# A change to a kernel

A Trainium2 kernel in raw Bass. Each change is traced through the code before it is run; then its result is given, and at the end why.

## The inputs

From the reference program:

~~~python
kernel_name = 'mk_conv_attn_hybrid_d2_conv_nchw256_r4_57004c'
~~~

The reference program's inputs, by name, type and shape:

~~~text
x: float32 [8, 64, 56, 56]
L0_conv_weight: float32 [64, 576]
L1_attn_Wq: float32 [64, 64]
L1_attn_bq: float32 [64]
L1_attn_Wk: float32 [64, 64]
L1_attn_bk: float32 [64]
L1_attn_Wv: float32 [64, 64]
L1_attn_bv: float32 [64]
L1_ffn_gate_w: float32 [64, 16]
L1_ffn_gate_b: float32 [16]
L1_ffn_w1: float32 [16, 64, 128]
L1_ffn_w2: float32 [16, 64, 128]
L1_ffn_w3: float32 [16, 128, 64]
~~~

## The kernel

This version passes the check below. Parts that the changes do not touch are left out, as marked.

~~~python
import concourse.bass as bass
from concourse import mybir
from contextlib import ExitStack
f32 = mybir.dt.float32
f32r = mybir.dt.float32r
i32 = mybir.dt.int32
u32 = mybir.dt.uint32
ALU = mybir.AluOpType
ACT = mybir.ActivationFunctionType
AX = mybir.AxisListType
BATCHES, CHANNELS, SIDE = 8, 64, 56
TOKENS = SIDE * SIDE
ROWS = 8
CHUNK = ROWS * SIDE
CHUNKS = TOKENS // CHUNK
ALL = BATCHES * CHUNKS
TILE = 112
PER = CHUNK // TILE
TILES = TOKENS // TILE
# ... lines 20 to 22 left out
EXPERTS, HIDDEN, TOP = 16, 128, 2
SLOTS = 128
SORTED_MOST = TOP * TOKENS // SLOTS + EXPERTS - 1
SLICE = -(-SORTED_MOST // CHUNKS)
PAIRS = SLICE // 2
SORTED_TILES = SLICE * CHUNKS
DIGIT = EXPERTS.bit_length() - 1
LAST_PAIRS = -(-(SORTED_MOST - SLICE * (CHUNKS - 1)) // 2)
ALL_PAIRS = PAIRS * (CHUNKS - 1) + LAST_PAIRS
FX_PARTS = ((0, 3), (3, PAIRS))
# ... lines 33 to 53 stand in the diff
GROUP = 4
Z_AFTER = 2
PROBS = 6
SHIFT = 26
# ... lines 58 to 63 stand in the diff
    def __call__(self, instruction, apart=False):
        instruction.then_inc(self.sem, 1)
        self.count += 1
        (wait_apart if apart else type(self.engine).wait_ge)(self.engine, self.sem, ONE + self.start + self.count)
class At:
    def __init__(self, u, c):
        self.u, self.c, self.static = u, c, isinstance(c, int)
        self.n = CHUNKS * u + c
        self.attends = 0 <= u < BATCHES
        self.ahead = self.attends and not (u == BATCHES - 1 and self.static and c == CHUNKS - 1)
# ... lines 74 to 113 stand in the diff
    sorted_x = [scratch(f"sorted_x{p}", (2 * ALL_PAIRS * SLOTS, 2 * CHANNELS)) for p in range(2)]
    sorted_y = [scratch(f"sorted_y{p}", (2 * ALL_PAIRS * SLOTS, CHANNELS)) for p in range(2)]
    kept = scratch("kept", (ALL, TILE, PER * CHANNELS))
    x_v = x.rearrange("b c h w -> b c (h w)")
    out_v = out.rearrange("b c h w -> b c (h w)")
    ctx = ExitStack()
    with ctx:
        def sb(name, shape, dt=f32):
            return ctx.enter_context(nc.sbuf_tensor(name, shape, dt))
# ... lines 123 to 126 left out
        before = sb("before", [TILE, TILE])
# ... lines 128 to 143 left out
        w12 = [sb(f"w12_{part}", [128, EXPERTS, 2 * HIDDEN], f32r) for part in ("hi", "lo")]
        w3s = sb("w3s", [HIDDEN, EXPERTS, CHANNELS])
# ... lines 146 to 151 left out
            sb(f"gn_{n}", [128, 1]) for n in ("mean", "d", "q", "e", "var", "rstd", "bias")]
# ... lines 153 to 174 left out
        xn2 = sb("xn2", [TILE, TILES, 2, CHANNELS], f32r)
# ... lines 176 to 182 left out
        gates = sb("gates", [TILE, 4, 2, TILES])
# ... lines 184 to 198 left out
        slot = sb("slot", [TILE, 4, TOP, TILES], u32)
        fx = sb("fx", [SLOTS, SLICE, 2, CHANNELS])
        fxT = sb("fxT", [128, 2 * SLOTS], f32r)
        th = sb("th", [SLOTS, 2, HIDDEN])
# ... lines 203 to 215 stand in the diff
        ps_m = [pb(f"ps_m{i}", [128, 512]) for i in range(2)]
        ps_o = pb("ps_o", [128, 512])
        ps_x = pb("ps_x", [128, 512])
# ... lines 219 to 221 left out
        names = """weights_in w12_in w_twice wt_done wt_ready aug_link aug_ready qk_prod_done qk_hi_ready qk_ready consts pool_chain
            w12_link w12_ready image_in w3_in x_st_in stats_done gn_link gn_mean_ready gn_mean_done gn_dev_ready gn_var_done
            gn_var_ready gn_rstd_ready gn_scale_ready xh_in xg_ready border_ready
            conv_done xconv_ready tt_done tok_ready ln_link ln_var ln_rstd xn_link xn_ready xt_done
            q_done q_ready k_ready
            qa_ready max_done max_red maxneg_ready shiftT_done shift_ready s_done p_ready pv_done
# ... lines 228 to 235 stand in the diff
        def cols(c):
            return bass.ds(c * CHUNK, CHUNK)
        def tiles(c):
            return bass.ds(c * PER, PER)
# ... lines 240 to 246 left out
        def _(sp):
            sp.wait_ge(started, 1)
# ... lines 249 to 262 left out
            def load_halo(b, c, count):
                wait_apart(sp, s["xconv_ready"], ONE + count)
                for half in range(2):
                    rows = halo(At(b - 1, c), half)
                    first = c * ROWS - 1 + half + rows.start
# ... lines 268 to 270 left out
                for half in range(2):
                    sp.dma_start(x_now[64 * half:64 * half + 64, :],
                                 x_v[b, :, bass.ds(c * CHUNK + half * (CHUNK // 2), CHUNK // 2)]).then_inc(s["xh_in"], 16)
            def load_slice(at, part):
                nxt = At(at.next_u, at.next_c) if at.static else None
                active, b, c, count = (at.active("experts"), at.batch("experts"), at.chunk("experts") + 1, PAIRS) \
                    if nxt is None else \
                    (nxt.active("experts"), nxt.batch("experts"), nxt.chunk("experts"), nxt.pair_count())
# ... lines 279 to 295 stand in the diff
                    wait_apart(sp, s["stats_done"], ONE + n)
# ... lines 297 to 306 stand in the diff
                    sp.dma_start(w3s[:], w3.rearrange("e h c -> h e c")).then_inc(s["w3_in"], 16)
                    load_halo(0, 0, 0)
                if at.u == -1:
                    for pair in [at.c, at.c + 1] if at.static and at.c == CHUNKS - 1 else [at.c]:
                        wait_apart(sp, s["w12_ready"], ONE + pair)
                        for half in range(2):
                            for m, w in enumerate((w1, w2)):
                                sp.dma_start((th, up)[m][64 * half:64 * half + 64],
                                             w[bass.ds(pair * 2, 2)].rearrange("e c h -> c e h")).then_inc(s["w12_in"], 16)
                if at.active("post"):
                    r = at.index("post")
                    wait_apart(sp, s["o_used"], ONE + r + 1)
                    sp.dma_start(kept[bass.ds(r, 1)].rearrange("a p c -> (a p) c"),
                                 t_now[:].rearrange("p a c -> p (a c)")).then_inc(s["t_out_dma"], 16)
                if at.active("pre") and following is not None:
# ... lines 322 to 356 stand in the diff
            chain = Link(pool, s["pool_chain"], 0)
            chain(g.memset(ident[:], 0.0))
            chain(g.affine_select(out=ident[:], in_=ident[:], compare_op=ALU.not_equal, fill=1.0, base=0,
# ... lines 360 to 384 left out
            chain(g.memset(wk_a[:, 0, 0:1], 0.0))
            chain(g.memset(w_out[:], 0.0))
# ... lines 387 to 427 stand in the diff
            def norm2(at):
# ... lines 429 to 437 stand in the diff
            iterations(pool, body)
        @block.scalar
        def _(act):
            a = nc.scalar
            act.wait_ge(started, 1)
            def normed(at):
                n = at.index("pre")
                act.wait_ge(s["gn_scale_ready"], ONE + at.batch("pre") + 1)
# ... lines 446 to 455 left out
                a.activation(tok_held[:], tok[:, tiles(at.c), :], ACT.Copy).then_inc(s["held"], 1)
            def tokens(at):
                n = at.index("pre")
                if at.attends:
                    act.wait_ge(s["held"], ONE + at.n + 1)
# ... lines 461 to 464 left out
            def turned(at):
                n = at.index("pre")
                act.wait_ge(s["xt_done"], ONE + n + 1)
                a.activation(k_a[at.batch("pre") % 2][:, cols(at.c)], ps_y[:, 0:CHUNK], ACT.Copy).then_inc(s["k_ready"], 1)
            def turned2(at):
# ... lines 470 to 473 left out
            def gate_exp(at):
                r = at.index("post")
# ... lines 476 to 483 stand in the diff
            def expert(at, name, pair):
                f = at.pairs_before() + pair
                if name == "fx":
                    act.wait_ge(s["fx_t_done"], ONE + f + 1)
                    act.wait_ge(s["h_done"], ONE + f)
                    a.activation(fxT[:], ps_z[:, 0:2 * SLOTS], ACT.Copy).then_inc(s["fxT_ready"], 1)
# ... lines 490 to 496 stand in the diff
                    act.wait_ge(s["y_done"], ONE + f)
                    a.activation(hidT[:], (ps_z if at.attends else ps_m[0])[:, 0:2 * SLOTS], ACT.Copy).then_inc(s["ht_ready"], 1)
# ... lines 499 to 510 stand in the diff
                    .then_inc(s["qa_ready"], 1)
            def next_shift(n):
                wait_apart(act, s["shiftT_done"], ONE + n + 1)
# ... lines 514 to 519 stand in the diff
                        a.activation(prob[(at.n * TILES + i) % PROBS][:], ps_s[i % 2][0:TILE, 0:CHUNK], ACT.Exp).then_inc(s["p_ready"], 1)
                    if i == Z_AFTER and at.active("post"):
                        act.wait_ge(s["pv_done"], ONE + at.index("post") * TILES + TILES)
                        act.wait_ge(s["outp_done"], ONE + at.index("post"))
                        a.activation(z_s[:], ps_o[:, 0:CHUNK], ACT.Copy).then_inc(s["z_ready"], 1)
# ... lines 525 to 533 stand in the diff
                        next_shift(at.n + 1)
                if at.u == -1 and at.static and at.c == CHUNKS - 1:
                    next_queries(0)
                    next_shift(0)
            iterations(act, body)
        @block.vector
        def _(dve):
# ... lines 541 to 582 left out
            def stats(at):
# ... lines 584 to 624 left out
            def norm1(at):
                n = at.index("pre")
                dve.wait_ge(s["tok_ready"], ONE + n + 1)
                layer_norm(Link(dve, s["ln_link"], n * 5), tok[:, tiles(at.c), :], "ln_var", ln_c, ln_s)
# ... lines 629 to 639 left out
            def next_queries(n):
                dve.wait_ge(s["qa_ready"], ONE + n + 1)
                here = bass.ds(n % 2, 1)
# ... lines 643 to 654 left out
            def attended(at):
# ... lines 656 to 658 left out
                dve.wait_ge(s["held"], ONE + r + 1)
# ... lines 660 to 668 left out
            def norm2(at):
                r = at.index("post")
                dve.wait_ge(s["o_used"], ONE + r + 1)
# ... lines 672 to 679 stand in the diff
                link(v.tensor_tensor(ln2_c[:], ln2_c[:], ln2_s[:, 3, :].unsqueeze(2).to_broadcast([TILE, PER, CHANNELS]),
                                     ALU.mult))
                link(v.tensor_copy(hi, ln2_c[:]))
                v.tensor_tensor(lo, ln2_c[:], hi.bitcast(f32), ALU.subtract).then_inc(s["r_xn_ready"], 1)
            def gate(at):
                r, b, here = at.index("post"), at.batch("post"), tiles(at.chunk("post"))
                dve.wait_ge(s["logit_done"], ONE + r + 1)
                link = Link(dve, s["r_link"], r * 4)
                v.tensor_tensor(logit[:], ps_y[0:TILE, 0:PER * EXPERTS].rearrange("p (t e) -> p t e", e=EXPERTS),
                                gate_bb[:].unsqueeze(1).to_broadcast([TILE, PER, EXPERTS]), ALU.add)\
                    .then_inc(s["logit_used"], 1)
                wait_apart(dve, s["logit_used"], ONE + r + 1)
# ... lines 692 to 704 left out
            def gates_of(at):
                r, b, here = at.index("post"), at.batch("post"), tiles(at.chunk("post"))
# ... lines 707 to 725 left out
                v.tensor_tensor(flat3(upto), flat3(upto), ps_y[0:TILE, 0:EXPERTS * TILES], ALU.add).then_inc(s["rank_ready"], 1)
# ... lines 727 to 759 left out
            route_links = {}
            def expert(at, name, pair):
# ... lines 762 to 794 stand in the diff
                        reduces(at.n + 1, range(done, reach))
                        done = reach
# ... lines 797 to 805 stand in the diff
                        route_pick(b)
                    if routes and i in ROUTE:
                        ROUTE[i](b, link)
                    if i == NEXT_QUERIES and at.ahead:
                        next_queries(at.n + 1)
                    if i == MAX_TO and at.ahead:
                        max_total(at.n + 1)
                assert not routes or link.count == 25, link.count
                if at.u == -1 and at.static and at.c == CHUNKS - 1:
                    next_queries(0)
                    reduces(0, range(TILES))
                    max_total(0)
                    expert_weights(CHUNKS)
            iterations(dve, body)
        @block.tensor
        def _(pe):
# ... lines 822 to 869 left out
            def weigh(n, u, first):
                if first == 0:
                    pe.wait_ge(s["z_ready"], ONE + n)
                for i in range(first, first + GROUP):
                    pe.wait_ge(s["p_ready"], ONE + n * TILES + (i + 1))
# ... lines 875 to 877 left out
            class Bank:
                def __init__(self):
                    self.readers = []
                def take(self, *readers):
                    for name, count in self.readers:
# ... lines 883 to 888 stand in the diff
                pe.wait_ge(s["xg_ready"], ONE + n + 1)
# ... lines 890 to 898 left out
            def tokens(at):
                n = at.index("pre")
                bank_y.take(("tok_ready", n + 1))
                wait_apart(pe, s["xconv_ready"], ONE + n + 1)
# ... lines 903 to 905 left out
            def turned(at):
# ... lines 907 to 919 left out
            def attended(at):
# ... lines 921 to 927 left out
            def turned2(at):
# ... lines 929 to 934 left out
            def gate(at):
                r = at.index("post")
                bank_y.take(("logit_used", r + 1))
                for j in range(PER):
# ... lines 939 to 946 stand in the diff
                    last = t.transpose(ps_y[:, j * TILE:(j + 1) * TILE], t_out[:, j, :], ident[0:TILE, 0:TILE])
                last.then_inc(s["c_t_done"], 1)
            def mean(at):
# ... lines 950 to 967 left out
            picked = {}
            def expert(at, name, pair):
                f = at.pairs_before() + pair
                if name == "fx":
                    if pair == FX_PARTS[0][0]:
                        pe.wait_ge(s["fx_a_in"], ONE + (at.index("experts") + 1) * 16)
                    if pair == FX_PARTS[1][0]:
                        pe.wait_ge(s["fx_b_in"], ONE + (at.batch("experts") * (CHUNKS - 1) + at.chunk("experts") + 1) * 16)
                    if pair == 0:
                        pe.wait_ge(s["w3_in"], ONE + 16)
                        pe.wait_ge(s["experts_ready"], ONE + at.batch("experts") + 1)
# ... lines 979 to 982 left out
                    last.then_inc(s["fx_t_done"], 1)
                    for part, (first, last) in enumerate(FX_PARTS):
                        if pair == first:
                            code = pe.value_load(
# ... lines 987 to 1000 stand in the diff
                    (bank_z if at.attends else bank_turn).take(("ht_ready", f + 1))
                    pe.wait_ge(s["hid_ready"], ONE + f + 1)
# ... lines 1003 to 1005 left out
                    last.then_inc(s["ht_done"], 1)
                elif name == "down":
                    (bank_x if at.attends else bank_down).take(("fy_ready", f + 1))
# ... lines 1009 to 1032 stand in the diff
                    reach = max_reach(i)
                    if at.ahead:
                        maxima(at.n + 1, at.next_u, range(done, min(done + 1, reach)))
                    first = i - 1 - GROUP
                    if i % GROUP == 1 and first >= 0 and at.attends:
                        weigh(at.n, at.u, first)
                    if i == 1 and at.active("post"):
                        weigh(at.index("post"), at.batch("post"), TILES - GROUP)
                    if at.ahead:
                        maxima(at.n + 1, at.next_u, range(min(done + 1, reach), reach))
                        done = reach
                    if i == NEXT_QUERIES and at.ahead:
                        queries(at.n + 1, at.next_u, at.next_c)
# ... lines 1046 to 1054 stand in the diff
                    if routes and i == 15:
                        route_total(at.batch("post"))
                    if routes and i == 16:
                        route_rank(at.batch("post"))
                if at.u == -1 and at.static and at.c == CHUNKS - 1:
                    queries(0, 0, 0)
                    maxima(0, 0, range(TILES))
                    bank_y.take()
                    shift(0)
# ... lines 1064 to 1068 left out
def kernel(**inputs):
# ... lines 1070 to 1074 left out
    for name in INPUTS:
        a = np.ascontiguousarray(inputs[name])
        arrays[f"in_{name}"] = a
        args.append(nc.dram_tensor(f"in_{name}", a.shape, mybir.dt.from_np(a.dtype), kind="ExternalInput").ap())
    args.append(nc.dram_tensor("out_x", (BATCHES, CHANNELS, SIDE, SIDE), f32, kind="ExternalOutput").ap())
    build(nc, *args)
    return run_bass_kernel_spmd(nc, [arrays], core_ids=[0]).results[0]["out_x"]
~~~

## The check

Each version is built for the chip and then run in the instruction-level simulator with its race detector on. The run must end, and the outputs must be finite and agree with the reference within bounds. A version can fail by a data race, a semaphore race, a deadlock, NaN or inf, wrong values, a read of memory that it has not written, or a refusal by the build. The simulator fills memory that was never written with NaN and refuses most reads of bytes that still belong to an earlier tile. The race detector takes semaphore waits and drains, with what follows from them, as order. Queue order serves between TensorE's matmuls and transposes, except in the row-tile case below; on another engine it does not order a compute instruction's write after an earlier compute instruction's read, whatever the distance. It also counts as data races, when nothing orders them, two engines on one PSUM bank and 32-partition quadrant, reads included; two matmuls from different row tiles of one tiling mode into one bank and quadrant; and two Pool instructions in which different Q7 cores both read or both write the same 16 partitions, the cores being counted from each operand's start partition. A wait on an engine's compute instruction covers its earlier compute instructions. Most reads of SBUF or PSUM bytes last written under another tensor's name are refused, padding included.

## Change 1, to the kernel above

~~~diff
--- before.py
+++ after.py
@@ -33,21 +33,22 @@
 OCOLS = CHANNELS + 1
 GN_EPS, LN_EPS = 1e-5, 1e-5
 ONE = 1
-ZEROS = 2 * 16 * CHUNKS
+ROWS_MOVED = 16 * TOP * PER
 assert SLICE % 2 == 0 and TOKENS % CHUNK == 0 and 0 < LAST_PAIRS <= FX_PARTS[0][1]
-LAG = {"pre": -CHUNKS, "post": 1, "scatter": 1 + CHUNKS, "experts": 1 + 2 * CHUNKS, "combine": 1 + 3 * CHUNKS}
+LAG = {"pre": -CHUNKS, "post": 1, "experts": CHUNKS + 4}
+SCATTERS = ((0,), (1, 2, 3), (4, 5, 6), (), (), (), ())
+COMBINES = {4: (0, 1), 5: (2, 3), 6: (4, 5), 7: (6,)}
+COMBINE_AT, COMBINED_AT = (11, 19), (12, 21)
+LAST = ALL + 2 * CHUNKS
 STEPS = [(2, "pre", "normed"),
          (4, "post", "attended"), (4, "post", "residual"), (4, "post", "norm2"), (4, "pre", "conv"), (4, "pre", "convolved"),
          (6, "held", "hold"), (7, "pre", "tokens"), (7, "post", "apply2"), (8, "post", "turned2"), (8, "pre", "norm1"),
          (10, "post", "gate"), (11, "post", "picked"), (12, "post", "gate_exp"), (12, "pre", "apply1"),
-         (13, "post", "gates"), (14, "pre", "turned"), (19, "combine", "combine"), (21, "combine", "combined"), (21, "stats", "stats"),
+         (13, "post", "gates"), (14, "pre", "turned"), (21, "stats", "stats"),
          (22, "stats", "mean"), (23, "stats", "deviation"), (24, "stats", "variance"), (25, "stats", "scale")]
 EXPERT_STEPS = sorted(
     (at + 5 * g, order, name, g) for g in range(PAIRS) for at, order, name in
     ((1, 1, "fx"), (3, 3, "hidden"), (3, 4, "gated"), (5, 0, "turn"), (7, 2, "down")))
-EXPERT_STEPS_ALONE = sorted(
-    (at + 4 * g, order, name, g) for g in range(PAIRS) for at, order, name in
-    ((0, 0, "fx"), (3, 0, "hidden"), (3, 1, "gated"), (5, 0, "turn"), (8, 1, "down")))
 NEXT_QUERIES = 0
 KEYS = slice(1, CHANNELS)
 MAX_FROM, MAX_TO = 2, 25
@@ -58,6 +59,8 @@
 def wait_apart(engine, sem, value):
     engine.wait_ge(sem, value)
     engine.nop(nofuse=True)
+def moved(count, parity):
+    return (count + 1 - parity) // 2 * ROWS_MOVED
 class Link:
     def __init__(self, engine, sem, start):
         self.engine, self.sem, self.start, self.count = engine, sem, start, 0
@@ -74,40 +77,49 @@
         self.next_u = u + 1 if self.static and c == CHUNKS - 1 else u
         self.next_c = 0 if self.static and c == CHUNKS - 1 else c + 1
     def index(self, stage):
-        first = CHUNKS * self.u - LAG[stage] + (self.c if self.static else 1)
-        last = first if self.static else first + CHUNKS - 3
-        if last < 0:
-            return 0
-        if first >= ALL:
-            return ALL
-        return CHUNKS * self.u - LAG[stage] + self.c
+        return min(max(self.n - LAG[stage], 0), ALL)
     def active(self, stage):
         if stage == "held":
             return self.attends
         if stage == "stats":
             return 0 <= self.u + 2 < BATCHES
-        first = CHUNKS * self.u - LAG[stage] + (self.c if self.static else 1)
-        return 0 <= first < ALL
+        return 0 <= self.n - LAG[stage] < ALL
+    def scatters(self):
+        return [CHUNKS * (self.u - 1) + c for c in SCATTERS[self.c]] if 0 <= self.u - 1 < BATCHES else []
+    def combines(self):
+        image, place = (self.u - 3, 7) if self.c == 0 else (self.u - 2, self.c)
+        chunks = COMBINES[place] if place in COMBINES and 0 <= image < BATCHES else ()
+        return [(slot + len(COMBINE_AT) - len(chunks), CHUNKS * image + c) for slot, c in enumerate(chunks)]
+    def combined_before(self):
+        return sum(len(At(*divmod(n, CHUNKS)).combines()) for n in range(self.n))
     def batch(self, stage):
-        return (CHUNKS * self.u - LAG[stage] + (self.c if self.static else 1)) // CHUNKS
+        return (self.n - LAG[stage]) // CHUNKS
     def pair_count(self):
         return LAST_PAIRS if self.static and self.chunk("experts") == CHUNKS - 1 else PAIRS
     def pairs_before(self):
         index = self.index("experts")
-        if isinstance(index, int):
-            return index // CHUNKS * ALL_PAIRS + index % CHUNKS * PAIRS
-        return self.batch("experts") * ALL_PAIRS + self.chunk("experts") * PAIRS
+        return index // CHUNKS * ALL_PAIRS + index % CHUNKS * PAIRS
     def chunk(self, stage):
         return self.index(stage) - CHUNKS * self.batch(stage)
+def alone_pairs():
+    bodies = [At(*divmod(n, CHUNKS)) for n in range(ALL, ALL + LAG["experts"])]
+    return [(at, pair) for at in bodies for pair in range(at.pair_count())]
+def expert_steps(at):
+    if at.attends:
+        return [(i, name, at, pair) for i, _, name, pair in EXPERT_STEPS
+                if at.active("experts") and pair < at.pair_count()]
+    steps, pairs = [], alone_pairs()
+    here = [k for k, (mine, _) in enumerate(pairs) if mine.n == at.n]
+    if here and here[-1] == len(pairs) - 1:
+        here += [len(pairs) + k for k in range(3)]
+    for place, k in enumerate(here):
+        for name, behind in (("fx", 0), ("hidden", 1), ("gated", 1), ("down", 3), ("turn", 2)):
+            if 0 <= k - behind < len(pairs):
+                steps.append((1 + 4 * place, name) + pairs[k - behind])
+    return steps
 def iterations(engine, body):
-    for u in range(-2, BATCHES + 4):
-        if u == -2:
-            body(At(u, CHUNKS - 1))
-        elif u < BATCHES + 3:
-            for c in range(CHUNKS):
-                body(At(u, c))
-        else:
-            body(At(u, 0))
+    for n in range(-CHUNKS - 1, LAST + 1):
+        body(At(*divmod(n, CHUNKS)))
 def build(nc, x, conv_w, wq, bq, wk, bk, wv, bv, gate_w, gate_b, w1, w2, w3, out):
     def scratch(name, shape):
         return nc.dram_tensor(name, shape, f32, kind="Internal").ap()
@@ -203,13 +215,12 @@
         up = sb("up", [SLOTS, 2, HIDDEN])
         hid = sb("hid", [SLOTS, 2, HIDDEN])
         hidT = sb("hidT", [HIDDEN, 2 * SLOTS])
-        fy = sb("fy", [SLOTS, SLICE, CHANNELS])
+        fy = [sb(f"fy{p}", [SLOTS, SLICE, CHANNELS]) for p in range(2)]
         spare = (w3s[:].rearrange("p e c -> p (e c)"),
                  fx[:].rearrange("p t a c -> p (t a c)"))
         first_image = [at[:, half * CHUNK:(half + 1) * CHUNK] for at in spare for half in range(2)] + [z_s[:], xn2T[:], x_st[:]]
-        got1 = sb("got1", [TILE, PER, CHANNELS])
-        got2 = sb("got2", [TILE, PER, CHANNELS])
-        tc = sb("tc", [TILE, PER, CHANNELS])
+        got = [[sb(f"got{p}_{m}", [TILE, PER, CHANNELS]) for m in range(TOP)] for p in range(2)]
+        tc = [sb(f"tc{p}", [TILE, PER, CHANNELS]) for p in range(2)]
         t_out = sb("t_out", [TILE, PER, 128])
         out_s = sb("out_s", [CHANNELS, CHUNK])
         ps_s = [pb(f"ps_s{i}", [128, 512]) for i in range(2)]
@@ -228,8 +239,8 @@
             z_ready outp_done o_link o_used t_out_dma
             ln2_link r_var r_rstd xn2_link r_xn_ready r_t_done r_t_ready logit_done r_link gates_link logit_used gate_d_ready gate_e_ready
             gate_ready picks_ready total_done total_ready rank_done rank_ready rt_link slots_ready experts_ready
-            held scattered fx_a_in fx_b_in fx_t_done fxT_ready h_done th_ready f_link hid_ready ht_done
-            ht_ready y_done fy_ready fy_out gathered tc_in c_link c_ready c_t_done out_ready
+            held zeroed scattered0 scattered1 fx_a_in fx_b_in fx_t_done fxT_ready h_done th_ready f_link hid_ready ht_done
+            ht_ready y_done fy_ready fy_out gathered0 gathered1 tc_in c_link c_ready c_t_done out_ready
             stored""".split()
         s = {n: ctx.enter_context(nc.semaphore(n)) for n in names}
         block = ctx.enter_context(nc.Block())
@@ -279,17 +290,17 @@
                 first, last = FX_PARTS[part]
                 if active and first < count:
                     if part == 0:
-                        wait_apart(sp, s["scattered"], ZEROS + (b + 1) * (16 * TOP * TILES))
+                        for parity in range(2):
+                            wait_apart(sp, s[f"scattered{parity}"], moved((b + 1) * CHUNKS, parity))
                     if at.active("experts"):
                         wait_apart(sp, s["fx_t_done"], ONE + at.pairs_before() + min(last, at.pair_count()))
                     last = min(last, count)
                     sp.dma_start(fx[:, 2 * first:2 * last, :, :].rearrange("p t a c -> p t (a c)"),
                                  sorted_x[b % 2][bass.ds((c * SLICE + 2 * first) * SLOTS, 2 * (last - first) * SLOTS)]
                                  .rearrange("(t p) c -> p t c", p=SLOTS)).then_inc((s["fx_a_in"], s["fx_b_in"])[part], 16)
-            def store_out(at):
-                k = at.index("combine")
+            def store_out(k):
                 wait_apart(sp, s["out_ready"], ONE + k + 1)
-                sp.dma_start(out_v[at.batch("combine"), :, cols(at.chunk("combine"))], out_s[:]).then_inc(s["stored"], 16)
+                sp.dma_start(out_v[k // CHUNKS, :, cols(k % CHUNKS)], out_s[:]).then_inc(s["stored"], 16)
             def body(at, following=None):
                 if at.active("stats") and at.u > -2:
                     n = at.n + 2 * CHUNKS
@@ -297,10 +308,10 @@
                     for half in range(2):
                         sp.dma_start(x_st[64 * half:64 * half + 64, :], x_v[at.u + 2, :, cols(at.c)])\
                             .then_inc(s["x_st_in"], 16)
-                if at.active("combine"):
-                    k = at.index("combine")
-                    wait_apart(sp, s["c_ready"], ONE + k)
-                    sp.dma_start(tc[:].rearrange("p a c -> p (a c)"),
+                for _, k in at.combines():
+                    if k >= 1:
+                        wait_apart(sp, s["c_ready"], ONE + k - 1)
+                    sp.dma_start(tc[k % 2][:].rearrange("p a c -> p (a c)"),
                                  kept[bass.ds(k, 1)].rearrange("a p c -> (a p) c")).then_inc(s["tc_in"], 16)
                 if at.u == -2:
                     sp.wait_ge(s["stats_done"], ONE + CHUNKS)
@@ -322,35 +333,26 @@
                     b, c = following
                     load_halo(b, c, at.index("pre") + 1)
                 load_slice(at, 0)
-                if at.active("combine") and at.attends:
-                    store_out(at)
                 load_slice(at, 1)
-                if at.active("combine") and not at.attends:
-                    store_out(at)
+                for _, k in at.combines():
+                    store_out(k)
                 if at.active("experts"):
                     many = 2 * at.pair_count()
                     wait_apart(sp, s["fy_ready"], ONE + at.pairs_before() + at.pair_count())
                     if at.batch("experts") >= 2:
-                        wait_apart(sp, s["gathered"], ZEROS + (at.batch("experts") - 1) * (16 * TOP * TILES))
+                        for parity in range(2):
+                            wait_apart(sp, s[f"gathered{parity}"], moved((at.batch("experts") - 1) * CHUNKS, parity))
                     sp.dma_start(sorted_y[at.batch("experts") % 2][bass.ds(at.chunk("experts") * (SLICE * SLOTS), many * SLOTS)]
-                                 .rearrange("(t p) c -> p t c", p=SLOTS), fy[:, 0:many, :]).then_inc(s["fy_out"], 16)
-            body(At(-2, CHUNKS - 1))
-            for u in range(-1, BATCHES + 4):
-                if u == BATCHES + 3:
-                    body(At(u, 0))
-                    break
-                body(At(u, 0), (u + 1, 1))
-                for c in range(1, CHUNKS - 2):
-                    body(At(u, c), (u + 1, c + 1))
-                five = At(u, CHUNKS - 2)
-                body(five, (u + 1, CHUNKS - 1))
-                body(At(u, CHUNKS - 1), (u + 2, 0) if u + 2 < BATCHES else None)
+                                 .rearrange("(t p) c -> p t c", p=SLOTS), fy[at.index("experts") % 2][:, 0:many, :]).then_inc(s["fy_out"], 16)
+            for n in range(-CHUNKS - 1, LAST + 1):
+                at, nxt = [At(*divmod(m, CHUNKS)) for m in (n, n + 1)]
+                body(at, (nxt.u + 1, nxt.c) if n >= -CHUNKS and nxt.u + 1 < BATCHES else None)
             sp.wait_ge(s["stored"], ONE + 16 * ALL)
         @block.gpsimd
         def _(pool):
             g = nc.gpsimd
             for n in names:
-                if n not in ("scattered", "gathered"):
+                if n not in ("zeroed", "scattered0", "scattered1", "gathered0", "gathered1"):
                     g.sem_inc(s[n], 1)
             g.sem_inc(started, 1)
             pool.wait_ge(started, 1)
@@ -387,41 +389,42 @@
             for half in range(2):
                 chain(g.memset(w_out[64 * half:64 * half + 1, CHANNELS:OCOLS], 1.0))
             chain(g.memset(t_out[:, :, CHANNELS:128], 0.0))
-            chain(g.memset(fy[:], 0.0))
+            chain(g.memset(fy[0][:], 0.0))
             g.memset(gn_q[:], 0.0).then_inc(s["consts"], 1)
             for p in range(2):
                 for c in range(CHUNKS):
                     many = min(SLICE, 2 * ALL_PAIRS - c * SLICE)
                     for half in range(2):
                         g.dma_start(sorted_x[p][c * SLICE * SLOTS:(c * SLICE + many) * SLOTS, half * CHANNELS:(half + 1) * CHANNELS]
-                                    .rearrange("(t p) c -> p t c", p=SLOTS), fy[:, 0:many, :])\
-                            .then_inc((s["scattered"], s["gathered"])[p], 16)
-            pool.wait_ge(s["scattered"], ZEROS + 0)
-            pool.wait_ge(s["gathered"], ZEROS + 0)
-            def scatter(at):
-                m, b = at.index("scatter"), at.batch("scatter")
+                                    .rearrange("(t p) c -> p t c", p=SLOTS), fy[0][:, 0:many, :])\
+                            .then_inc(s["zeroed"], 16)
+            pool.wait_ge(s["zeroed"], 4 * 16 * CHUNKS)
+            def scatter(m):
+                b, c = divmod(m, CHUNKS)
                 wait_apart(pool, s["slots_ready"], ONE + b + 1)
-                wait_apart(pool, s["scattered"], ZEROS + m * (16 * TOP * PER))
+                if m >= 2:
+                    wait_apart(pool, s[f"scattered{m % 2}"], m // 2 * ROWS_MOVED)
                 wait_apart(pool, s["r_xn_ready"], ONE + m + 1)
                 if b >= 2:
                     wait_apart(pool, s["fx_a_in"], ONE + (b - 1) * CHUNKS * 16)
                     wait_apart(pool, s["fx_b_in"], ONE + (b - 1) * (CHUNKS - 1) * 16)
-                for j in range(at.chunk("scatter") * PER, (at.chunk("scatter") + 1) * PER):
+                for j in range(c * PER, (c + 1) * PER):
                     for k in range(TOP):
                         g.indirect_dma_start(
                             out=sorted_x[b % 2], out_offset=bass.IndirectOffsetOnAxis(ap=slot[:, b % 4, k, j:j + 1], axis=0),
-                            in_=xn2[:, j, :, :].bitcast(f32).rearrange("p a c -> p (a c)"), in_offset=None).then_inc(s["scattered"], 16)
-            def gather(at):
-                k, b = at.index("combine"), at.batch("combine")
+                            in_=xn2[:, j, :, :].bitcast(f32).rearrange("p a c -> p (a c)"), in_offset=None).then_inc(s[f"scattered{m % 2}"], 16)
+            def gather(k):
+                b, c = divmod(k, CHUNKS)
                 wait_apart(pool, s["fy_out"], ONE + (b + 1) * CHUNKS * 16)
-                wait_apart(pool, s["c_ready"], ONE + k)
+                if k >= 1:
+                    wait_apart(pool, s["c_ready"], ONE + k - 1)
                 wait_apart(pool, s["slots_ready"], ONE + b + 1)
                 for j in range(PER):
-                    tile = at.chunk("combine") * PER + j
-                    for m, got in enumerate((got1, got2)):
+                    tile = c * PER + j
+                    for m in range(TOP):
                         g.indirect_dma_start(
-                            out=got[:, j, :], out_offset=None, in_=sorted_y[b % 2],
-                            in_offset=bass.IndirectOffsetOnAxis(ap=slot[:, b % 4, m, tile:tile + 1], axis=0)).then_inc(s["gathered"], 16)
+                            out=got[k % 2][m][:, j, :], out_offset=None, in_=sorted_y[b % 2],
+                            in_offset=bass.IndirectOffsetOnAxis(ap=slot[:, b % 4, m, tile:tile + 1], axis=0)).then_inc(s[f"gathered{k % 2}"], 16)
             def norm1(at):
                 wait_apart(pool, s["ln_var"], ONE + at.index("pre") + 1)
                 g.tensor_tensor(ln_s[:, 3, :], ln_s[:, 2, :], minus_half[0:TILE, :], ALU.pow).then_inc(s["ln_rstd"], 1)
@@ -429,9 +432,18 @@
                 wait_apart(pool, s["r_var"], ONE + at.index("post") + 1)
                 g.tensor_tensor(ln2_s[:, 3, :], ln2_s[:, 2, :], minus_half[0:TILE, :], ALU.pow).then_inc(s["r_rstd"], 1)
             def body(at):
-                for stage, name in (("scatter", scatter), ("post", norm2), ("pre", norm1), ("combine", gather)):
-                    if at.active(stage):
-                        name(at)
+                early = at.scatters() if at.c else []
+                early = early[:1] if at.attends else early
+                for m in early:
+                    scatter(m)
+                if at.active("post"):
+                    norm2(at)
+                if at.active("pre"):
+                    norm1(at)
+                for _, k in at.combines():
+                    gather(k)
+                for m in at.scatters()[len(early):]:
+                    scatter(m)
                 if at.active("stats") and at.static and at.c == CHUNKS - 1:
                     wait_apart(pool, s["gn_var_ready"], ONE + at.u + 3)
                     g.tensor_tensor(gn_rstd[:], gn_var[:], minus_half[:, 0:1], ALU.pow).then_inc(s["gn_rstd_ready"], 1)
@@ -476,8 +488,7 @@
                 act.wait_ge(s["gate_d_ready"], ONE + r + 1)
                 act.wait_ge(s["gate_ready"], ONE + r)
                 a.activation(gate_e[:], gate_d[:], ACT.Exp).then_inc(s["gate_e_ready"], 1)
-            def combined(at):
-                k = at.index("combine")
+            def combined(k):
                 act.wait_ge(s["c_t_done"], ONE + k + 1)
                 act.wait_ge(s["stored"], ONE + k * 16)
                 a.activation(out_s[:], ps_y[0:CHANNELS, 0:CHUNK], ACT.Copy).then_inc(s["out_ready"], 1)
@@ -490,7 +501,7 @@
                 elif name == "hidden":
                     act.wait_ge(s["h_done"], ONE + f + 1)
                     act.wait_ge(s["hid_ready"], ONE + f)
-                    a.activation(th[:], ps_x[:].rearrange("p (t m h) -> p t m h", t=2, m=2)[:, :, 0, :],
+                    a.activation(th[:], (ps_x if at.attends else ps_s[f % 2])[:].rearrange("p (t m h) -> p t m h", t=2, m=2)[:, :, 0, :],
                                  ACT.Tanh, scale=0.5).then_inc(s["th_ready"], 1)
                 elif name == "turn":
                     act.wait_ge(s["ht_done"], ONE + f + 1)
@@ -499,12 +510,12 @@
                 elif name == "down":
                     act.wait_ge(s["y_done"], ONE + f + 1)
                     if pair == 0:
-                        act.wait_ge(s["fy_out"], ONE + at.index("experts") * 16)
-                    a.activation(fy[:, 2 * pair:2 * pair + 2, :],
+                        act.wait_ge(s["fy_out"], ONE + max(at.index("experts") - 1, 0) * 16)
+                    a.activation(fy[at.index("experts") % 2][:, 2 * pair:2 * pair + 2, :],
                                  (ps_x if at.attends else ps_m[1])[:, 0:2 * CHANNELS].rearrange("p (t c) -> p t c", c=CHANNELS),
                                  ACT.Copy, scale=0.5).then_inc(s["fy_ready"], 1)
             events = {"normed": normed, "hold": hold, "tokens": tokens, "turned": turned,
-                      "turned2": turned2, "gate_exp": gate_exp, "combined": combined}
+                      "turned2": turned2, "gate_exp": gate_exp}
             def next_queries(n):
                 act.wait_ge(s["q_done"], ONE + n + 1)
                 a.activation(q_a[:, bass.ds(n % 2, 1), :].rearrange("p a c -> p (a c)"), ps_y[:, 0:CHUNK], ACT.Copy)\
@@ -514,6 +525,7 @@
                 a.activation(q_a[0:1, bass.ds(n % 2, 1), :].rearrange("p a c -> p (a c)"), ps_y[0:1, 0:CHUNK], ACT.Copy)\
                     .then_inc(s["shift_ready"], 1)
             def body(at):
+                experts = expert_steps(at)
                 for i in range(TILES):
                     if at.attends:
                         act.wait_ge(s["s_done"], ONE + at.n * TILES + (i + 1))
@@ -525,9 +537,12 @@
                     for step, stage, name in STEPS:
                         if step == i and name in events and at.active(stage):
                             events[name](at)
-                    for step, _, name, pair in (EXPERT_STEPS if at.attends else EXPERT_STEPS_ALONE):
-                        if step == i and at.active("experts") and pair < at.pair_count():
-                            expert(at, name, pair)
+                    for place, k in at.combines():
+                        if i == COMBINED_AT[place]:
+                            combined(k)
+                    for step, name, mine, pair in experts:
+                        if step == i:
+                            expert(mine, name, pair)
                     if i == NEXT_QUERIES and at.ahead:
                         next_queries(at.n + 1)
                     if i == SHIFT and at.ahead:
@@ -672,8 +687,8 @@
                 layer_norm(Link(dve, s["ln2_link"], r * 5), t_now[:], "r_var", ln2_c, ln2_s)
             def apply2(at):
                 r = at.index("post")
-                if at.active("scatter"):
-                    dve.wait_ge(s["scattered"], ZEROS + (at.index("scatter") + 1) * (16 * TOP * PER))
+                if r >= CHUNKS:
+                    dve.wait_ge(s[f"scattered{(r - CHUNKS) % 2}"], ((r - CHUNKS) // 2 + 1) * ROWS_MOVED)
                 dve.wait_ge(s["r_rstd"], ONE + r + 1)
                 link = Link(dve, s["xn2_link"], r * 2)
                 hi, lo = [xn2[:, tiles(at.chunk("post")), part, :] for part in range(2)]
@@ -762,33 +777,35 @@
                 f = at.pairs_before() + pair
                 if name == "gated":
                     dve.wait_ge(s["th_ready"], ONE + f + 1)
-                    both = ps_x[:].rearrange("p (t m h) -> p t m h", t=2, m=2)
+                    both = (ps_x if at.attends else ps_s[f % 2])[:].rearrange("p (t m h) -> p t m h", t=2, m=2)
                     v.scalar_tensor_tensor(out=up[:], in0=th[:], scalar=1.0, in1=both[:, :, 0, :],
                                            op0=ALU.add, op1=ALU.mult).then_inc(s["f_link"], 1)
                     dve.wait_ge(s["f_link"], ONE + f + 1)
                     dve.wait_ge(s["ht_done"], ONE + f)
                     v.tensor_tensor(hid[:], up[:], both[:, :, 1, :], ALU.mult).then_inc(s["hid_ready"], 1)
-            def combine(at):
-                k, b = at.index("combine"), at.batch("combine")
-                dve.wait_ge(s["gathered"], ZEROS + (k + 1) * (16 * TOP * PER))
+            def combine(k):
+                b, c = divmod(k, CHUNKS)
+                dve.wait_ge(s[f"gathered{k % 2}"], (k // 2 + 1) * ROWS_MOVED)
                 dve.wait_ge(s["tc_in"], ONE + (k + 1) * 16)
                 link = Link(dve, s["c_link"], k * 2)
-                for m, got in enumerate((got1, got2)):
-                    last = v.tensor_tensor(got[:], got[:], gates[:, b % 4, m, tiles(at.chunk("combine"))].unsqueeze(2)
+                first, second = got[k % 2]
+                for m in range(TOP):
+                    last = v.tensor_tensor(got[k % 2][m][:], got[k % 2][m][:], gates[:, b % 4, m, tiles(c)].unsqueeze(2)
                                            .to_broadcast([TILE, PER, CHANNELS]), ALU.mult)
                 link(last)
-                link(v.tensor_tensor(got1[:], got1[:], got2[:], ALU.add))
+                link(v.tensor_tensor(first[:], first[:], second[:], ALU.add))
                 dve.wait_ge(s["c_t_done"], ONE + k)
-                v.tensor_tensor(t_out[:, :, 0:CHANNELS], tc[:], got1[:], ALU.add).then_inc(s["c_ready"], 1)
+                v.tensor_tensor(t_out[:, :, 0:CHANNELS], tc[k % 2][:], first[:], ALU.add).then_inc(s["c_ready"], 1)
             events = {"normed": border, "convolved": conv, "norm1": norm1,
                       "apply1": apply1, "residual": attended, "norm2": norm2, "apply2": apply2, "picked": gate,
-                      "gates": gates_of, "combine": combine,
+                      "gates": gates_of,
                       "stats": stats, "deviation": last_of_image(deviation), "scale": last_of_image(scale)}
             def body(at):
                 routes = at.static and at.c == 0 and at.active("post")
                 b = at.batch("post")
                 done = 0
                 link = Link(dve, s["rt_link"], b * 25)
+                experts = expert_steps(at)
                 for i in range(TILES):
                     if at.ahead:
                         reach = max_reach(i)
@@ -797,9 +814,12 @@
                     for step, stage, name in STEPS:
                         if step == i and name in events and at.active(stage):
                             events[name](at)
-                    for step, _, name, pair in (EXPERT_STEPS if at.attends else EXPERT_STEPS_ALONE):
-                        if step == i and at.active("experts") and pair < at.pair_count():
-                            expert(at, name, pair)
+                    for place, k in at.combines():
+                        if i == COMBINE_AT[place]:
+                            combine(k)
+                    for step, name, mine, pair in experts:
+                        if step == i:
+                            expert(mine, name, pair)
                     if i == 3 and at.u == -1:
                         expert_weights(at.c)
                     if routes and i == 14:
@@ -883,6 +903,7 @@
                         wait_apart(pe, s[name], ONE + count)
                     self.readers = list(readers)
             bank_x, bank_y, bank_z, bank_turn, bank_down = Bank(), Bank(), Bank(), Bank(), Bank()
+            bank_h = [Bank(), Bank()]
             def conv(at):
                 n = at.index("pre")
                 bank_z.take(("xconv_ready", n + 1))
@@ -939,8 +960,7 @@
                     last = t.matmul(ps_y[0:TILE, j * EXPERTS:(j + 1) * EXPERTS], xn2T[:, j * TILE:(j + 1) * TILE],
                                     gate_s[:], start=True, stop=True)
                 last.then_inc(s["logit_done"], 1)
-            def combined(at):
-                k = at.index("combine")
+            def combined(k):
                 bank_y.take(("out_ready", k + 1))
                 wait_apart(pe, s["c_ready"], ONE + k + 1)
                 for j in range(PER):
@@ -987,14 +1007,14 @@
                                 codes[0:1, at.batch("experts") % 4, bass.ds(at.chunk("experts"), 1), part:part + 1]
                                 .rearrange("p a b -> p (a b)"), min_val=0, max_val=EXPERTS ** (2 * (last - first)) - 1)
                             for j in range(2 * (last - first)):
-                                picked[2 * first + j] = (code >> (j * DIGIT)) & (EXPERTS - 1)
+                                picked[2 * (f - pair + first) + j] = (code >> (j * DIGIT)) & (EXPERTS - 1)
                 elif name == "hidden":
-                    bank_x.take(("hid_ready", f + 1))
+                    (bank_x if at.attends else bank_h[f % 2]).take(("hid_ready", f + 1))
                     pe.wait_ge(s["fxT_ready"], ONE + f + 1)
                     for j in range(2):
                         for part in range(2):
-                            last = t.matmul(ps_x[:, j * 2 * HIDDEN:(j + 1) * 2 * HIDDEN], fxT[:, j * SLOTS:(j + 1) * SLOTS],
-                                            w12[part][:, bass.ds(picked[2 * pair + j], 1), :].rearrange("p a b -> p (a b)"),
+                            last = t.matmul((ps_x if at.attends else ps_s[f % 2])[:, j * 2 * HIDDEN:(j + 1) * 2 * HIDDEN], fxT[:, j * SLOTS:(j + 1) * SLOTS],
+                                            w12[part][:, bass.ds(picked[2 * f + j], 1), :].rearrange("p a b -> p (a b)"),
                                             start=(part == 0), stop=(part == 1))
                     last.then_inc(s["h_done"], 1)
                 elif name == "turn":
@@ -1009,24 +1029,29 @@
                     pe.wait_ge(s["ht_ready"], ONE + f + 1)
                     for j in range(2):
                         last = t.matmul((ps_x if at.attends else ps_m[1])[:, j * CHANNELS:(j + 1) * CHANNELS], hidT[:, j * SLOTS:(j + 1) * SLOTS],
-                                        w3s[:, bass.ds(picked[2 * pair + j], 1), :].rearrange("p a b -> p (a b)"),
+                                        w3s[:, bass.ds(picked[2 * f + j], 1), :].rearrange("p a b -> p (a b)"),
                                         start=True, stop=True)
                     last.then_inc(s["y_done"], 1)
             events = {"conv": conv, "tokens": tokens, "turned": turned,
-                      "attended": attended, "turned2": turned2, "gate": gate, "combined": combined, "mean": mean,
+                      "attended": attended, "turned2": turned2, "gate": gate, "mean": mean,
                       "variance": variance}
             def body(at):
-                pre, post, k = (at.index(n) for n in ("pre", "post", "combine"))
-                bank_x.readers = [("fy_ready", at.pairs_before())]
-                bank_z.readers = [("ht_ready", at.pairs_before()), ("xconv_ready", pre)]
-                bank_turn.readers = [("ht_ready", at.pairs_before()), ("max_red", ALL * TILES)]
-                bank_down.readers = [("fy_ready", at.pairs_before()), ("max_red", ALL * TILES)]
-                bank_y.readers = [] if at.attends and not (at.static and at.c == 0) else \
-                    [("k_ready", pre), ("logit_used", post), ("out_ready", k),
-                     ("rank_ready", min(max(at.u - (at.static and at.c == 0), 0), BATCHES)),
+                pre, post = (at.index(n) for n in ("pre", "post"))
+                if at.n <= ALL:
+                    bank_x.readers = [("fy_ready", at.pairs_before())]
+                    bank_z.readers = [("ht_ready", at.pairs_before()), ("xconv_ready", pre)]
+                if at.n == ALL:
+                    for bank in bank_h:
+                        bank.readers = [("p_ready", ALL * TILES)]
+                    for bank in (bank_turn, bank_down):
+                        bank.readers = [("max_red", ALL * TILES)]
+                bank_y.readers = [] if at.attends and at.c else \
+                    [("k_ready", pre), ("logit_used", post), ("out_ready", at.combined_before()),
+                     ("rank_ready", min(max(at.u - (at.c == 0), 0), BATCHES)),
                      ("gn_var_ready", min(max(at.u + 2, 0), BATCHES))]
                 routes = at.static and at.c == 0 and at.active("post")
                 done = 0
+                experts = expert_steps(at)
                 for i in range(TILES):
                     if at.attends:
                         scores(at, i)
@@ -1046,9 +1071,12 @@
                     for step, stage, name in STEPS:
                         if step == i and name in events and at.active(stage):
                             events[name](at)
-                    for step, _, name, pair in (EXPERT_STEPS if at.attends else EXPERT_STEPS_ALONE):
-                        if step == i and at.active("experts") and pair < at.pair_count():
-                            expert(at, name, pair)
+                    for place, k in at.combines():
+                        if i == COMBINED_AT[place]:
+                            combined(k)
+                    for step, name, mine, pair in experts:
+                        if step == i:
+                            expert(mine, name, pair)
                     if i == SHIFT and at.ahead:
                         bank_y.take()
                         shift(at.n + 1)
~~~

### Trace

1. Hunks in order.
 - Constants: `ZEROS` goes. `ROWS_MOVED`=16·2·4=128, experts lag 15→11, and `SCATTERS`/`COMBINES` tables and `LAST`=70 arrive. `combine` leaves `STEPS`, and `EXPERT_STEPS_ALONE` goes.
 - `moved` counts same-parity chunks.
 - `At`: `index` is clamped; `scatters`, `combines`, `combined_before`, `alone_pairs` and `expert_steps` are new; `iterations` runs n=-8..70.
 - Buffers: `fy`, `got` and `tc` are doubled by parity.
 - Semaphores: `zeroed`, `scattered0/1`, `gathered0/1`.
 - SP: `load_slice` waits on both parities, `tc` waits are one looser, `store_out` now follows `load_slice(at, 1)`, and the sorted_y store reads `fy[index % 2]`.
 - Pool: zeroing waits on `zeroed`; scatter, gather and body order change.
 - ACT, DVE, PE: `combined(k)`/`combine(k)` come from `at.combines()`. The tail uses `ps_s[f % 2]` for hidden. Experts run from `expert_steps(at)`, and `picked` is indexed by `2 * f + j`.

2. Zeroing. The loop issues 2·7·2=28 DMAs of 16, which is 448. `pool.wait_ge(s["zeroed"], 4 * 16 * CHUNKS)` waits 448, and `zeroed` is in the list that gets no starting 1. `fy[0]` is memset before it is read. Nothing reads `fy[1]` before ACT writes it. The counts agree.

3. Can two increments meet one scattered wait? Scatter m waits `m // 2 * ROWS_MOVED` on its own parity.
 - m=2 waits 128 on `scattered0`, all of m=0. m=3 waits 128 on `scattered1`, all of m=1. m=55 waits 27·128, all 27 earlier odd chunks.
 - Only one chunk per semaphore is in flight, so every wait means a full set.
 - `moved(7,0)`=4·128 and `moved(7,1)`=3·128 match chunks 0,2,4,6 and 1,3,5.
 - `apply2` at r=7 waits `scattered0` ≥128, the read of the same xn2 tiles by m=0. Closed.

4. Is sorted_x overwritten while fx still loads? Scatter of image b waits for (b-1)·7 a-loads and (b-1)·6 b-loads. The last chunk has two pairs, so it has no b-load. This covers image b-2. Closed.

5. Double-buffered combine.
 - The tc load k waits `c_ready` ≥ ONE+k-1, so combine k-2 is done, and it was the last reader of `tc[k%2]`. `gather` has the same wait for `got[k%2]`.
 - sorted_y store of image b waits for gathers of images 0..b-2.
 - Image b gathers first at body (b+2,4). Experts chunk 6 of b is at n=7b+17, which is (b+2,3), so the last fy store precedes the gather's need.

6. Does moving `store_out` block ACT in attending bodies? `combined(k+1)` at i=21 waits `stored` for k. SP issues that store only after `load_slice(at, 1)`, which waits for the fx transposes of all five pairs. Pair 4's fx is at i=1+20=21 on PE, behind `combined(k+1)`'s transposes. Those need `out_ready` k+1 (ACT i=12) and `c_ready` k+2 (DVE i=19). Fx pair 4 needs bank z free from turn 3 (ACT i=20). None of these needs ACT's i=21 store wait, so the chain ends.

7. fy reuse. ACT down pair 0 waits `fy_out` ≥ ONE+max(idx-1,0)·16, so store idx-2 is complete and `fy[idx%2]` is free.

8. The tail pipeline, n=56..66. Constants: SORTED_MOST=6272//128+15=49+15=64, SLICE=10, PAIRS=5, LAST_PAIRS=ceil((64-60)/2)=2. `alone_pairs` gives:
 - n=56 (index 45, image 6 chunk 3): k=0..4
 - n=57 (46): k=5..9
 - n=58 (47, chunk 5): k=10..14
 - n=59 (48, chunk 6): k=15,16
 - n=60 (49, image 7 chunk 0): k=17..21

 At place k the emitted order is fx(k), hidden(k-1), gated(k-1), down(k-3), turn(k-2).

9. Ordinary tail hand-over, n=56 to 57. SP in body 56 issues both slice loads for 57, then waits `fy_ready` through k=4. Down(4) is at place k=7, which is body 57, i=9. PE's fx(5), fx(6) and fx(7) need, of the slice loads, only the a-load already issued by SP in body 56. Down(4) runs, SP proceeds, and body 57's tc load precedes any DVE need. This hand-over works.

10. The short body. Where is down(14), the last pair of index 47? It is at place k=17. Body 59 holds only k=15 and 16, so it emits down(12) and down(13). Down(14) falls in body 60 at i=1, two bodies after its own.

11. PE at that place. The first entry is fx(17), with index 49 and pair 0: `pe.wait_ge(s["fx_a_in"], ONE + (at.index("experts") + 1) * 16)`, which is 1+50·16=801. The 50th a-load is slice 49. `load_slice` works for `nxt`, so SP issues it in body 59.

12. SP at that time. Before body 59 it must finish body 58, whose last lines are `wait_apart(sp, s["fy_ready"], ONE + at.pairs_before() + at.pair_count())` and the sorted_y store. pairs_before for index 47 is 6·32+25=217, so the wait is for 1+222. Count 222 is f=221, which is k=14.

13. Close the loop. `fy_ready` for f=221 comes from ACT down(14), which waits `y_done` ONE+222. That comes from PE down(14), which stands behind fx(17) in PE's in-order stream. PE waits for slice 49's load. SP issues it only after `fy_ready` for f=221.

14. Could another path release it?
 - Entries within one i are run in list order, since the tail `steps` is not sorted, so fx precedes down.
 - The extra three places are added only to the body ending at the last pair (k=48, n=66).
 - SP has no earlier load of slice 49: body 58's `load_slice` calls are for index 48 only.
 - The removed `EXPERT_STEPS_ALONE` drained each body within itself; the new schedule does not.

 The cycle SP→ACT→PE→SP stands on every schedule.

15. Other tail places, briefly. `bank_h` first waits `p_ready` ALL·28 before reusing `ps_s`. `bank_turn` and `bank_down` wait `max_red`. `picked` keyed by 2·(f-pair+first)+j agrees with 2·f+j, so overlapping slices keep separate registers. Whether the final `kept` write is waited for lies in left-out lines.

16. Weighing. The parity semaphores, buffers and sorted-buffer waits close. The certain fault is the short last slice: a depth of three pairs outruns a body of two, so SP's store wait for index 47 depends on PE work behind a load SP has not issued. The forecast is a hang near the tail, at body 60, with no earlier fault found in the printed lines.

Verdict before the run: it deadlocks (chance of passing: 3 in 100).

### Result

The version failed with a semaphore race.

~~~text
SemaphoreRace: DVE (I-17075) waits for semaphore $198 tc_in >= 17, which can be met by SP (I-534) (incremented it to 17) and also by SP (I-537) (incremented it to 33): on hardware the wait may pass after either.
~~~

## Trying a fix

DVE's `combine(0)` waits for `tc_in` >= 17. SP's loads I-534 (k=0) and I-537 (k=1) raise that semaphore to 17 and 33. The loosened wait `ONE + k - 1` lets load 1 start without combine 0, so neither load's increments are ordered and load 1's can fill the count. For these loads, step 5 checked only buffer reuse. One semaphore per parity is needed: load k+2 follows combine k. A tighter wait would undo the double buffering. `fy_out` has a loosened wait too: `max(at.index("experts") - 1, 0)` allows two stores in flight, so it is split as a precaution, including the gather's wait. Steps 10 to 14 found a separate hang, which holds: `fx(17)` precedes `down(14)`. Placing "down" before "fx" releases SP's store without needing slice 49.

~~~diff
--- before.py
+++ after.py
@@ -114,5 +114,5 @@
         here += [len(pairs) + k for k in range(3)]
     for place, k in enumerate(here):
-        for name, behind in (("fx", 0), ("hidden", 1), ("gated", 1), ("down", 3), ("turn", 2)):
+        for name, behind in (("down", 3), ("fx", 0), ("hidden", 1), ("gated", 1), ("turn", 2)):
             if 0 <= k - behind < len(pairs):
                 steps.append((1 + 4 * place, name) + pairs[k - behind])
@@ -241,5 +241,5 @@
             gate_ready picks_ready total_done total_ready rank_done rank_ready rt_link slots_ready experts_ready
             held zeroed scattered0 scattered1 fx_a_in fx_b_in fx_t_done fxT_ready h_done th_ready f_link hid_ready ht_done
-            ht_ready y_done fy_ready fy_out gathered0 gathered1 tc_in c_link c_ready c_t_done out_ready
+            ht_ready y_done fy_ready fy_out0 fy_out1 gathered0 gathered1 tc_in0 tc_in1 c_link c_ready c_t_done out_ready
             stored""".split()
         s = {n: ctx.enter_context(nc.semaphore(n)) for n in names}
@@ -313,5 +313,5 @@
                         wait_apart(sp, s["c_ready"], ONE + k - 1)
                     sp.dma_start(tc[k % 2][:].rearrange("p a c -> p (a c)"),
-                                 kept[bass.ds(k, 1)].rearrange("a p c -> (a p) c")).then_inc(s["tc_in"], 16)
+                                 kept[bass.ds(k, 1)].rearrange("a p c -> (a p) c")).then_inc(s[f"tc_in{k % 2}"], 16)
                 if at.u == -2:
                     sp.wait_ge(s["stats_done"], ONE + CHUNKS)
@@ -344,5 +344,6 @@
                             wait_apart(sp, s[f"gathered{parity}"], moved((at.batch("experts") - 1) * CHUNKS, parity))
                     sp.dma_start(sorted_y[at.batch("experts") % 2][bass.ds(at.chunk("experts") * (SLICE * SLOTS), many * SLOTS)]
-                                 .rearrange("(t p) c -> p t c", p=SLOTS), fy[at.index("experts") % 2][:, 0:many, :]).then_inc(s["fy_out"], 16)
+                                 .rearrange("(t p) c -> p t c", p=SLOTS), fy[at.index("experts") % 2][:, 0:many, :])\
+                        .then_inc(s[f"fy_out{at.index('experts') % 2}"], 16)
             for n in range(-CHUNKS - 1, LAST + 1):
                 at, nxt = [At(*divmod(m, CHUNKS)) for m in (n, n + 1)]
@@ -416,5 +417,6 @@
             def gather(k):
                 b, c = divmod(k, CHUNKS)
-                wait_apart(pool, s["fy_out"], ONE + (b + 1) * CHUNKS * 16)
+                for parity in range(2):
+                    wait_apart(pool, s[f"fy_out{parity}"], ONE + ((b + 1) * CHUNKS + 1 - parity) // 2 * 16)
                 if k >= 1:
                     wait_apart(pool, s["c_ready"], ONE + k - 1)
@@ -511,5 +513,5 @@
                     act.wait_ge(s["y_done"], ONE + f + 1)
                     if pair == 0:
-                        act.wait_ge(s["fy_out"], ONE + max(at.index("experts") - 1, 0) * 16)
+                        act.wait_ge(s[f"fy_out{at.index('experts') % 2}"], ONE + at.index("experts") // 2 * 16)
                     a.activation(fy[at.index("experts") % 2][:, 2 * pair:2 * pair + 2, :],
                                  (ps_x if at.attends else ps_m[1])[:, 0:2 * CHANNELS].rearrange("p (t c) -> p t c", c=CHANNELS),
@@ -787,5 +789,5 @@
                 b, c = divmod(k, CHUNKS)
                 dve.wait_ge(s[f"gathered{k % 2}"], (k // 2 + 1) * ROWS_MOVED)
-                dve.wait_ge(s["tc_in"], ONE + (k + 1) * 16)
+                dve.wait_ge(s[f"tc_in{k % 2}"], ONE + (k // 2 + 1) * 16)
                 link = Link(dve, s["c_link"], k * 2)
                 first, second = got[k % 2]
~~~

Each new semaphore has one transfer in flight, because the next of its parity follows the wait on the previous one. The counts are k//2+1 loads and index//2 stores; the gather waits for both parities. `down(k-3)` still precedes `turn(k-2)`, which needs its `y_done`, and needs only the previous place's `turn`. Two more semaphores bring little risk. A race or a stall that rests on left-out lines may still be hidden. Chance of passing: 77 in 100.

The patched version passed the check.

The run confirms the patched version as a whole, though not on a chip. The patch cures the race and keeps both buffers. No run tested the `fy_out` split or the "down" move alone, so no run proves either of them needed. The forecast's "needs only the previous place's `turn`" is false: PE's `down` also takes `fy_ready` through its bank, and ACT's waits for `fy_out0` or `fy_out1` at pair 0. Nor is one semaphore per parity needed, as the try says: SP could instead wait on the shared `tc_in` for load k-1 before it issues load k, which orders the increments without holding load k for combine k-1.

## Why change 1 failed

Unless what its engine already knows from earlier waits meets it, a wait on a count that DMAs raise is safe only if each increment that it does not count is ordered after the wait or after the increments counted. Before change 1, SP's `ONE + k` held load k until combine k-1 had waited for load k-1. On a chip, the Trainium skill's page "DMA: Bandwidth & Descriptors" says, engines finish independently, so `combine` could add stale parts of `tc[0]`.

The trace in hindsight. Step 5 took `ONE+k-1` only as proof that the buffer was free. It never asked what the looser wait does to the shared `tc_in`, although step 3 had put that question to the scatters. Following the first two trips of `for _, k in at.combines():` would have shown it.

Step 7's "store idx-2 is complete" does not follow from `ONE + max(at.index("experts") - 1, 0) * 16`. That value counts idx-1 stores, and the wait alone does not keep store idx-1 from supplying part of it. No message named `fy_out`.

The tail cycle of steps 10 to 14 recounts correctly: 217+5=222, with down(14) behind fx(17) in body 60. It lies far later than the first combine, and its hang was not run; the patched version removes it by order within a place. Step 9 speaks of a `tc` load in body 57, but that body is u=8, c=1, for which `combines()` returns nothing; the slip does not affect the hand-over. Step 16 wrongly counted the buffer waits as closed, and ranked this hang first while the earlier race stood open.

To carry over. When a change loosens the wait before a DMA, recheck its completion semaphore as well as its buffer: list the DMAs that can be in flight on it at each wait, starting with the first two trips, and check that each increment the wait does not count is ordered after the wait or after the increments it counts.
